# A change to a kernel

A Trainium2 kernel in raw Bass. Each change is traced through the code before it is run; then its result is given, and at the end why.

## The inputs

From the reference program:

~~~python
kernel_name = 'mk_seq_preln_d2_jaxref_r8_4c7b14'
~~~

The reference program's inputs, by name, type and shape:

~~~text
L0_attn_z: float32 [4, 1024, 128]
L0_attn_W_qkv: float32 [384, 128]
L0_ffn_w_gate: float32 [352, 128]
L0_ffn_w_up: float32 [352, 128]
L0_ffn_w_down: float32 [128, 352]
L1_attn_w_qkv: float32 [384, 128]
L1_attn_w_out: float32 [128, 128]
L1_attn_b_out: float32 [128]
L1_ffn_router_w: float32 [128, 8]
L1_ffn_w1: float32 [8, 128, 512]
L1_ffn_w2: float32 [8, 512, 128]
L1_ffn_bias: float32 [1, 1, 128]
~~~

## The kernel

This version passes the check below. Parts that the changes do not touch are left out, as marked.

~~~python
from contextlib import ExitStack
import numpy as np
import concourse.bass as bass
from concourse import mybir
F32 = mybir.dt.float32
BF16 = mybir.dt.bfloat16
I32 = mybir.dt.int32
U32 = mybir.dt.uint32
ALU = mybir.AluOpType
ACT = mybir.ActivationFunctionType
AX = mybir.AxisListType
B, N, D = 4, 1024, 128
H, DH = 16, 8
P = 128
TOK = B * N
T = TOK // P
TB = N // P
CH = 512
NCH = TOK // CH
TC = CH // P
HG = 4
G = B * H // HG
VH = DH + 1
VW = 32
# ... lines 25 to 27 left out
SCALE = float(DH) ** -0.5
I = 352
FC = [(0, 128), (128, 128), (256, 96)]
QB = 16
E = 8
F = 512
FE = F // P
CAP = TOK // E
SLOTS = 2 * E * CAP
ROW = D + 3
WHO = D + 2
# ... lines 39 to 45 left out
class Chain:
    def __init__(self, engine, sem):
        self.engine, self.sem, self.n = engine, sem, 0
    def inc(self, instruction):
        self.n += 1
        instruction.then_inc(self.sem, 1)
        return self.n
    def link(self, instruction):
        self.engine.wait_ge(self.sem, self.inc(instruction))
def bc(ap, n):
    return ap.unsqueeze(2).broadcast_to([ap.shape[0], ap.shape[1], n])
class Program:
    def __init__(self, nc, ctx):
        self.nc, self.ctx = nc, ctx
        self.X = ctx.enter_context(nc.sbuf_tensor("X", [P, T, D], F32))
# ... lines 61 to 68 left out
        self.taken = nc.dram_tensor("tokens_taken", [SLOTS, ROW], F32, kind="Internal").ap()
        self.made = [nc.dram_tensor(f"tokens_made{k}", [TOK, D], F32, kind="Internal").ap() for k in range(2)]
class FfnWeights:
    def __init__(self, p, c):
        nc = p.nc
        def sb(name, shape):
            return c.enter_context(nc.sbuf_tensor(name, shape, F32))
# ... lines 76 to 81 left out
        self.s_w = c.enter_context(nc.semaphore("ffn_weights_loaded"))
# ... lines 83 to 111 left out
        ch = self.steps
# ... lines 113 to 130 left out
def load_phase(p, x, fw, w_gate, w_up, w_down):
    nc = p.nc
    with ExitStack() as c:
        s_x = [c.enter_context(nc.semaphore(f"batch_loaded{b}")) for b in range(B)]
        s_c = c.enter_context(nc.semaphore("constants_made"))
# ... lines 136 to 178 left out
def project_phase(p, w_qkv, stacks, fw):
# ... lines 180 to 182 left out
    RING = 3
    STORES = 5
    with ExitStack() as c:
        def sb(name, shape, dt=F32):
            return c.enter_context(nc.sbuf_tensor(tag + name, shape, dt))
        def sem(name):
            return c.enter_context(nc.semaphore(name))
        mv, rstd = sb("mv", [P, T, 2]), sb("rstd", [P, T])
        xn, xt = sb("xn", [P, T, D]), sb("xt", [P, TOK])
        raw, w = sb("raw", [P, 3, D]), sb("w", [P, 3, D])
        rest = sb("rest", [P, RING, CH])
# ... lines 194 to 196 left out
        s_std, s_d = sem("std_taken"), sem("dve_steps")
# ... lines 198 to 200 left out
        s_w, s_wt, s_wk = sem("weights_loaded"), sem("weights_turned"), sem("weights_kept")
# ... lines 202 to 206 left out
        U = len(units)
# ... lines 208 to 215 left out
        def _(pe):
# ... lines 217 to 220 left out
            def bank(u):
                if u >= 2:
                    pe.wait_ge(s_tk, u - 1)
                return psT[u % 2]
# ... lines 225 to 343 left out
class Plain(Values):
    CLEARS = 6
    SETS = 3
    def __init__(self, p, c, values):
# ... lines 348 to 352 left out
        self.rest = [[c.enter_context(nc.sbuf_tensor(f"plain_rest{n}_{i}", [P, HG // 2, N], BF16))
# ... lines 354 to 391 left out
        for to, src in self.top_copies(g):
            sp.dma_start(to, src).then_inc(self.s_lt[g % self.SETS], 16)
    def load_rests(self, sp, g):
        for to, src in self.rest_copies(g):
# ... lines 396 to 425 left out
def softmax_phase(p, stacks, rotary, fw):
# ... lines 427 to 431 left out
    RING = 3
# ... lines 433 to 438 left out
        for half in range(HALVES):
# ... lines 440 to 450 left out
    with ExitStack() as c:
        def sb(name, shape, dt=F32):
            return c.enter_context(nc.sbuf_tensor(name, shape, dt))
        def sem(name):
            return c.enter_context(nc.semaphore(name))
# ... lines 456 to 461 left out
        rd, y = sb("rden", [P, TB * HG]), sb("quotients", [P, TB * HG, DH])
        psS = [c.enter_context(nc.psum_tensor(f"psS{i}", [P, CH], F32)) for i in range(RING)]
        psM = [c.enter_context(nc.psum_tensor(f"psM{i}", [P, 2, CH], F32)) for i in range(2)]
        psO = c.enter_context(nc.psum_tensor("psO", [P, CH], F32))
        s_sh = sem("shift_loaded")
        s_s, s_e = sem("scores_made"), sem("exps_done")
        s_av, s_ev = sem("halves_summed"), sem("sums_kept")
# ... lines 469 to 477 left out
        def _(pe):
# ... lines 479 to 501 left out
            def two_scores(g, half, i):
                cq, j = half // TB, half % TB
# ... lines 504 to 515 left out
            def av(g, half, part):
                n = g * HALVES + half
                cq, j = half // TB, half % TB
# ... lines 519 to 549 left out
            def earlier(g, half, part):
# ... lines 551 to 575 left out
        def _(act):
# ... lines 577 to 581 left out
            for g in range(G):
                for half in range(HALVES):
# ... lines 584 to 586 left out
                    for i, h in enumerate(HEADS):
                        u = n * HG + i
                        act.wait_ge(s_s, u + 1)
                        act.activation(pr[n % SLOTS_P][:, h, :], psS[u % RING][:, :], ACT.Exp,
                                       scale=SCALE).then_inc(s_e, 1)
# ... lines 592 to 597 left out
        def _(dve):
# ... lines 599 to 626 left out
            def merge(g):
                n = use["merge", g, 0]
                b, hg = g // HG, g % HG
                ps = psM[n % 2][:, :, :].rearrange("p e (x w) -> p (e x) w", w=VW)
# ... lines 631 to 637 left out
                xs = p.X[:, b * TB:(b + 1) * TB, hg * HG * DH:(hg + 1) * HG * DH]
                dve.tensor_tensor(xs, xs, y[:, :, :].rearrange("p (t h) d -> p t (h d)", t=TB), ALU.add).then_inc(s_mg, 1)
# ... lines 640 to 674 left out
WIDE = [(0, [[(0, 0)], [(1, 0), (3, CH - P)]]),
# ... lines 676 to 680 left out
NDEN = HG * TB
QUAD_ORDER = [("wide", 0), ("lone", 0), ("wide", 1), ("wide", 2), ("wide", 3), ("lone", 1)]
def causal_order():
    seq, d = [], 0
# ... lines 685 to 691 stand in the diff
    at, free = {}, 0
    for i, num in enumerate(NUMS):
        kind, n, h = num
        if kind == "wide" and h < HG - 1:
            continue
        free = max(free, seq.index(num) + 3)
# ... lines 698 to 702 left out
    ch.link(dve.tensor_reduce(amax, v, AX.X, ALU.max, apply_absolute_value=True))
# ... lines 704 to 715 left out
def paced(tasks, banks, kept, patient=()):
    left, done, order = list(tasks), {}, []
    names = {t[0] for t in left}
    vector, bank, now = 0.0, [0.0] * banks, 0.0
    while left:
        best = None
        for t in left:
            label, kind, cost, needs, first = t
            if any(x in names and x not in done for x in needs):
                continue
            ready = max([first] + [done[x] for x in needs if x in done])
            if kind == "slot":
                at = max(ready, min(bank))
                begin = max(vector, at + REACH)
            elif kind == "vector":
                at = begin = max(ready, vector)
            else:
                at = begin = ready
            key = begin - (URGENT if label[0] == "m" and ready <= vector else 0.0) + (PATIENT if label in patient else 0.0)
            if best is None or key < best[0]:
                best = (key, begin, at, t)
        _, begin, at, t = best
        label, kind, cost, needs, first = t
        while kept and kept[0] <= begin:
            kept.pop(0)
            if kind != "other":
                begin += 0.75 / UNIT
        end = begin + (cost / UNIT if kind != "pause" else cost)
        if kind in ("slot", "vector"):
            vector = end
        if kind == "slot":
            bank[bank.index(min(bank))] = end + 0.5
        done[label] = end
        if label[0] != "send":
            now = max(now, at)
        if label[0] == "d" and banks == 1:
            order.append((now, ("d_head",) + label[1:]))
            now += 1.0
        order.append((begin if label[0] == "send" else now, label))
        left.remove(t)
    return sorted(order, key=lambda x: x[0])
def middle_tasks(n, U):
    tasks = [(("norm", n, "f"), "vector", 3.8, [("s", n - 1, 1, 1), ("v", n - 1, 1)], 0.0)]
    for c in range(2):
        tasks.append((("apply", n, "f", c), "vector", 1.4, [("norm", n, "f")], 0.0))
        tasks.append((("round_x", n, c), "vector", 5.0, [("apply", n, "f", c)], 0.0))
        tasks.append((("x", n, c), "slot", 0.7, [("round_x", n, c)], 0.0))
    for t in range(TB):
        tasks.append((("g", n, t), "slot", 0.5, [("x", n, t // TC)], 0.0))
    tasks.append((("silu", n), "other", 6.0, [("g", n, t) for t in range(TB)], 0.0))
    for t in range(TB):
        tasks.append((("u", n, t), "slot", 0.5, [("silu", n)], 0.0))
        if t % 2:
            tasks.append((("round_h", n, t // 2), "vector", 7.0, [("u", n, t), ("u", n, t - 1)], 0.0))
    for c in range(2):
        for t in range(c * TC, (c + 1) * TC):
            tasks.append((("h", n, t), "slot", 0.55, [("round_h", n, t // 2), ("d", n, c - 1)], 0.0))
        tasks.append((("d", n, c), "slot", 0.7, [("h", n, t) for t in range(c * TC, (c + 1) * TC)], 0.0))
        tasks.append((("stats", n, c), "vector", 1.2, [("d", n, c)], 0.0))
    tasks.append((("norm", n, "p"), "vector", 3.8, [("stats", n, 0), ("stats", n, 1)], 0.0))
    for c in range(2):
        tasks.append((("apply", n, "p", c), "vector", 1.4, [("norm", n, "p")], 0.0))
        tasks.append((("px", n, c), "slot", 0.7, [("apply", n, "p", c)], 0.0))
    earlier = []
    for c in range(2):
        for k in range(2):
            tasks.append((("a", n, c, k), "slot", 2.5, [("px", n, c)] + earlier, 0.0))
            tasks.append((("s", n, c, k), "slot", 3.0, [("a", n, c, k)], 0.0))
            earlier = [("s", n, c, k)]
        tasks.append((("v", n, c), "slot", 0.7, [("px", n, c)], 0.0))
    last = [("s", n, c, k) for c in range(2) for k in range(2)] + [("v", n, c) for c in range(2)]
# ... lines 787 to 814 stand in the diff
                            send[:, b % 2, i, :], None, bounds_check=SLOTS - 1, oob_is_err=False).then_inc(s_sent[k][b % 2], 16)
def late_phase(p, fw, stacks, send, slots, experts, s_sent, rotary, w_qkv, w_out, b_out, router):
    nc = p.nc
    seq = causal_order()
    sums = causal_sums(seq)
    U = len(seq)
# ... lines 821 to 827 stand in the diff
    kept = sorted(g * U + u for g in range(G) for u in after)
    merge_at = max(after) - U + 2.0
    tasks, patient = [], set()
# ... lines 831 to 844 stand in the diff
        n0 = len(bank_of)
        for _, label in plan:
            if label[0] in SLOT_KINDS:
                k = len(bank_of)
# ... lines 849 to 851 left out
                earlier.append(max((x for x in range(k) if bank_of[x] == bank_of[k]), default=None))
    LEAD_SLOTS = sum(1 for _, x in plans[0] if x[0] in SLOT_KINDS)
    by_act, kept_at, counts = set(), {}, {"dve": 0, "act": 0}
    for label, k in use.items():
# ... lines 856 to 858 left out
        engine = "act" if act_keeps else "dve"
        counts[engine] += 1
        kept_at[label] = (engine, counts[engine])
    slot_label = list(use)
    lead_kept = {e: max(kept_at[x][1] for x in slot_label[:LEAD_SLOTS] if kept_at[x][0] == e) for e in ("act", "dve")}
    rows_at, units, hq_at = {}, [], {}
    for plan in plans:
        for _, label in plan:
            if label[0] == "round_x":
                rows_at["x", label[1], label[2]] = len(rows_at) + 1
            if label[0] == "apply" and label[2] != "f":
                rows_at["px" if label[2] == "p" else "rt", label[1], label[3]] = len(rows_at) + 1
            if label[0] in ("a", "s"):
                units.append(label)
# ... lines 873 to 878 stand in the diff
        def sem(name):
            return c.enter_context(nc.semaphore(name))
        values = sb("late_values", [P, 2 * HG, TB, HG * DH])
        pr = [sb(f"cprobs{i}", [P, HG, 2, CH]) for i in range(2)]
        ex = [sb(f"exps{i}", [P, 2, CH], BF16) for i in range(EX)]
        O = [sb(f"rotary_sums{i}", [P, N]) for i in range(2)]
        den = sb("den", [P, G * NDEN])
# ... lines 886 to 894 left out
        rest = area[:, 2 * CH:4 * CH].rearrange("p (b n) -> p b n", b=2)
        PART = PARTS * CH // 2
        part = [x.bitcast(BF16).rearrange("p (j n) -> p j n", j=PARTS) for x in (
            area[:, 4 * CH:4 * CH + PART], ht_area[:, 0:PART], ht_area[:, PART:2 * PART])]
        w = sb("l_w", [P, 5, D])
# ... lines 900 to 906 stand in the diff
        top, total = sb("r_top", [P, TB]), sb("r_total", [P, TB])
        lg, e = sb("r_logits", [P, TB, E]), sb("r_ex", [P, TB, E])
        best, which = sb("r_best", [P, TB, 8]), sb("r_which", [P, TB, 8], U32)
        whichf = sb("r_whichf", [P, 2, TB])
        hot, before = sb("r_hot", [P, 2, TB, E]), sb("r_before", [P, 2, TB, E])
        taken, pos, full = sb("r_taken", [P, 2, E]), sb("r_pos", [P, 2, TB]), sb("r_full", [P, 2, TB])
        psS = [c.enter_context(nc.psum_tensor(f"cpsS{i}", [P, 2, CH], F32)) for i in range(3)]
        psO = c.enter_context(nc.psum_tensor("cpsO", [P, CH], F32))
        psB = c.enter_context(nc.psum_tensor("cpsB", [P, CH], F32))
        banks = [psB[:, :]] + [psS[i][:, j, :] for i in range(3) for j in range(2)]
        raw = y[:, 0:4, :]
        s_f, s_kd, s_ka = sem("banks_filled"), sem("banks_kept_by_dve"), sem("banks_kept_by_act")
        s_d, s_rows, s_si, s_hq = sem("dve_steps"), sem("rows_ready"), sem("gates_made"), sem("hidden_quantised")
        s_y, s_p1, s_p2 = sem("quotients_ready"), sem("part1_made"), sem("part2_made")
        s_st = [sem(f"parts_stored{i}") for i in range(STORES)]
        s_vk, s_sub, s_ex = sem("values_kept"), sem("logits_shifted"), sem("choice_exps_done")
        s_hot, s_slot, s_c, s_who = sem("choices_made"), sem("slots_made"), sem("constants_made"), sem("token_numbers_made")
        s_w, s_tab, s_wt, s_wk = sem("weights_loaded"), sem("tables_loaded"), sem("weights_turned"), sem("weights_kept")
        s_s, s_e = sem("cscores_made"), sem("cexps_done")
        s_av, s_ev, s_oz = sem("chunks_summed"), sem("csums_kept"), sem("psO_cleared")
# ... lines 927 to 929 left out
        def bank(label):
            return banks[bank_of[use[label]]]
        def wait_kept(engine, label):
            by, count = kept_at[label]
# ... lines 934 to 939 stand in the diff
        def _(pe):
            begun = set()
            def part_of(g, cq, j, h, out):
                a = first_column(cq, j)
                kr, qr = stacks.stacks[3][g % 2], stacks.stacks[2][g % 2]
                diagonal = j >= TC * cq
                ins = pe.matmul(out, kr[:, h, j * P:(j + 1) * P], qr[:, h, cq * CH + a:(cq + 1) * CH],
# ... lines 947 to 951 left out
            def scores(g, u):
                n = g * U + u
                kind, x, y_ = seq[u]
                if n >= 3:
                    pe.wait_ge(s_e, n - 2)
# ... lines 957 to 962 left out
                elif kind == "wide":
                    cq, halves = WIDE[x]
# ... lines 965 to 973 left out
            def chunk_sum(g, kind, x, chunk):
                if kind == "wide":
                    cq, halves = WIDE[x]
                    parts = halves[chunk]
                    last = place[kind, x, HG - 1]
                else:
                    cq, parts, last = x, [(TC * x + 2, 0)], place[kind, x, 0]
                pe.wait_ge(s_e, g * U + last + 1)
                if (kind, x, chunk) == ("wide", 0, 0):
                    pe.wait_ge(stacks.s_v, g + 1)
                if chunk == 0 and kind == "wide" and x < 2 and (g or x):
                    pe.wait_ge(s_ev, g * 2 + x)
# ... lines 986 to 999 left out
            def fill(label):
# ... lines 1001 to 1005 left out
                if earlier[use[whole]] is not None and whole not in begun:
                    wait_kept(pe, slot_label[earlier[use[whole]]])
# ... lines 1008 to 1011 left out
                if kind in ("x", "px", "rt"):
                    pe.wait_ge(s_rows, rows_at[label])
# ... lines 1014 to 1028 left out
                elif kind in ("a", "s"):
                    cc, k = label[2:]
                    wait_kept(pe, ("px", n, cc))
                    ins = pe.matmul(to[:, :], w[:, k if kind == "a" else 3 + k, :], xt[:, cc * CH:(cc + 1) * CH],
                                    start=True, stop=True)
                elif kind == "v":
                    wait_kept(pe, ("px", n, label[2]))
                    for i in range(TC):
# ... lines 1037 to 1043 stand in the diff
                elif kind == "fy":
                    pe.wait_ge(s_y, 2 * n + label[2] + 1)
                    for i in range(TC):
                        ins = pe.transpose(to[:, i * P:(i + 1) * P], y[:, label[2] * TC + i, :], p.ident[:, :])
                elif kind == "fo":
                    wait_kept(pe, ("fy", n, label[2]))
                    for i in range(TC):
                        ins = pe.matmul(to[:, i * P:(i + 1) * P], yt[:, i * P:(i + 1) * P], wo[:, :], start=True, stop=True)
                elif kind == "l":
                    wait_kept(pe, ("rt", n, label[2]))
# ... lines 1054 to 1064 stand in the diff
            pe.wait_ge(fw.s_wq, 2)
            for j, (at, width) in enumerate(FC):
                ins = pe.transpose(banks[1][0:width, j * P:(j + 1) * P], fw.rawd[:, at:at + width], p.ident[:, :])
            ins.then_inc(s_wt, 1)
            for k in range(2):
                for j, (at, width) in enumerate(FC):
                    ins = pe.transpose(banks[2 + k][:, at:at + width], fw.raw[0:width, 3 * k + j, :], p.ident[0:width, 0:width])
                ins.then_inc(s_wt, 1)
            pe.wait_ge(s_w, 16 * 4)
            for t in range(4):
                ins = pe.transpose(banks[4][:, t * P:(t + 1) * P], raw[:, t, :], p.ident[:, :])
            ins.then_inc(s_wt, 1)
# ... lines 1077 to 1080 left out
            pe.wait_ge(s_kd, lead_kept["dve"])
# ... lines 1082 to 1097 left out
            pe.wait_ge(s_e, G * U)
# ... lines 1099 to 1101 left out
        def _(act):
            def keep_weights():
                act.wait_ge(s_wt, 1)
                act.activation(wd[:, 0:2, :], banks[1][:, 0:2 * P].rearrange("p (c d) -> p c d", c=2), ACT.Copy).then_inc(s_wk, 1)
                last = FC[2][1]
                act.activation(wd[0:last, 2, :], banks[1][0:last, 2 * P:3 * P], ACT.Copy).then_inc(s_wk, 1)
                for k in range(2):
                    act.wait_ge(s_wt, k + 2)
                    act.activation(wg[:, k, :], banks[2 + k][:, 0:I], ACT.Copy).then_inc(s_wk, 1)
                act.wait_ge(s_wt, 4)
# ... lines 1112 to 1120 left out
                act.activation(wo[:, :], banks[4][:, 3 * D:4 * D], ACT.Copy).then_inc(s_wk, 1)
            def work(label):
                kind, n = label[:2]
                if kind == "silu" and n:
# ... lines 1125 to 1132 stand in the diff
                        cc = label[2]
                        if kind == "px":
                            wait_read(act, ("u", n, cc * TC + TC - 1))
                        act.activation(xt[:, cc * CH:(cc + 1) * CH], bank(label), ACT.Copy).then_inc(s_ka, 1)
                    elif kind == "g":
                        act.activation(gate[:, label[2], :], bank(label)[:, 0:I], ACT.Silu).then_inc(s_ka, 1)
                    else:
                        t = label[2]
                        if t >= TC:
                            wait_read(act, ("d", n, t // TC - 1))
                        act.activation(ht[:, t % HTS, :, :], bank(label)[:, 0:3 * P].rearrange("p (c d) -> p c d", c=3),
                                       ACT.Copy).then_inc(s_ka, 1)
            def exps(g, u):
# ... lines 1146 to 1157 stand in the diff
                older, other = QUAD_ORDER[quad - 2], g if quad >= 2 else g - 1
                if y_ == 0 and other >= 0:
                    act.wait_ge(s_av, other * SUMS + done[older[0], older[1], 1 if older[0] == "wide" else 0])
                act.wait_ge(s_s, n + 1)
                if kind == "wide":
                    act.activation(pr[quad % 2][:, y_, :, :], psS[n % 3][:, :, :], ACT.Exp, scale=SCALE).then_inc(s_e, 1)
                else:
                    act.activation(pr[quad % 2][:, :, 0, 0:LONE],
                                   psS[n % 3][:, :, :].rearrange("p b (h n) -> p (b h) n", n=LONE), ACT.Exp,
                                   scale=SCALE).then_inc(s_e, 1)
# ... lines 1168 to 1171 left out
            for g in range(G):
                for u in range(U):
                    exps(g, u)
                    while todo and todo[0][0] <= g * U + u:
                        work(todo.pop(0)[1])
            for _, label in todo:
                work(label)
            for _, label in plans[2]:
                work(label)
        @block.vector
# ... lines 1182 to 1190 stand in the diff
                for i, t in enumerate(ts):
                    ch.inc(dve.bn_aggr(mv[:, i, :], p.stats[:, t, :]))
                dve.wait_ge(s_d, ch.n)
                ch.link(dve.tensor_scalar(ve[:, :], mv[:, :, 1], EPS, None, ALU.add))
                ch.link(dve.tensor_scalar(rstd[:, :].bitcast(I32), ve[:, :].bitcast(I32), -0.5, RSQRT_BITS, ALU.mult, ALU.add))
                ch.link(dve.tensor_scalar(ve[:, :], ve[:, :], -0.5, None, ALU.mult))
                for _ in range(3):
                    ch.link(dve.tensor_tensor(tmp[:, :], rstd[:, :], rstd[:, :], ALU.mult))
                    ch.link(dve.tensor_tensor(tmp[:, :], tmp[:, :], ve[:, :], ALU.mult))
                    ch.link(dve.scalar_tensor_tensor(rstd[:, :], tmp[:, :], 1.5, rstd[:, :], ALU.add, ALU.mult))
            def apply(n, kind, cc):
                mv, rstd = means[kind == "r"], stds[kind == "r"]
# ... lines 1203 to 1218 left out
                else:
                    ins.then_inc(s_rows, 1)
# ... lines 1221 to 1224 left out
            def round_rows(n, cc):
# ... lines 1226 to 1230 left out
                dve.tensor_tensor(rows, rows, bc(amax[:, 0:nb], QB), ALU.mult).then_inc(s_rows, 1)
                applied.append((n, "x", cc))
                rounded.append((s_rows, len(applied)))
            def round_hidden(n, i):
                after_last_round()
                dve.wait_ge(s_kd, max(kept_at["u", n, 2 * i][1], kept_at["u", n, 2 * i + 1][1]))
                rows = gate[:, 2 * i:2 * i + 2, :].rearrange("p t (n q) -> p (t n) q", q=QB)
                ch.link(round_fp4(dve, ch, rows, amax[:, :], rs[:, :], magic[:, :].rearrange("p (n q) -> p n q", q=QB)))
                dve.tensor_tensor(rows, rows, bc(amax[:, :], QB), ALU.mult).then_inc(s_hq, 1)
                rounded.append((s_hq, hq_at[n, i]))
            def add_rows(n, cc, label):
                xs = p.X[:, n * TB + cc * TC:n * TB + (cc + 1) * TC, :].rearrange("p t d -> p (t d)")
                dve.tensor_tensor(xs, xs, bank(label), ALU.add).then_inc(s_kd, 1)
# ... lines 1244 to 1246 left out
            def two_parts(u, src, release):
# ... lines 1248 to 1256 left out
                else:
                    ins.then_inc(s_kd, 1)
                    dve.wait_ge(s_kd, release)
                dve.tensor_copy(at[:, 1, :], rest[:, u % 2, :]).then_inc(s_p1, 1)
            def plain_unit(label):
# ... lines 1262 to 1264 left out
                ch.link(dve.tensor_tensor(rot[:, :], bank(label), tab[:, 0, at:at + CH], ALU.mult))
                two_parts(unit_at[label], bank(label), kept_at[label][1])
            def turned_unit(label):
                n, cc, k = label[1:]
                at = cc * CH
                dve.tensor_tensor(rot2[:, :], bank(label), tab[:, 1, at:at + CH], ALU.mult).then_inc(s_kd, 1)
                dve.wait_ge(s_kd, kept_at[label][1])
                ch.link(dve.tensor_tensor(rot[:, :], rot[:, :], rot2[:, :], ALU.add))
                two_parts(unit_at[label], rot[:, :], None)
# ... lines 1274 to 1290 stand in the diff
                dve.tensor_tensor(to, src, r, ALU.mult).then_inc(s_kd, 1)
# ... lines 1292 to 1349 stand in the diff
                    round_rows(n, label[2])
                elif kind == "round_h":
                    round_hidden(n, label[2])
                elif kind == "stats":
                    dve.wait_ge(s_kd, kept_at["d", n, label[2]][1])
# ... lines 1355 to 1371 stand in the diff
                        else:
                            wait_read(dve, ("v", n - 1, cc))
                            wait_read(dve, ("s", n - 1, cc, 1))
                        dve.tensor_copy(xt[:, cc * CH:(cc + 1) * CH], bank(label)).then_inc(s_kd, 1)
                    elif kind == "g":
# ... lines 1377 to 1379 left out
                        dve.tensor_copy(gate[:, cc, :], bank(label)[:, 0:I]).then_inc(s_kd, 1)
                    elif kind == "u":
# ... lines 1382 to 1385 left out
                        dve.tensor_tensor(gate[:, cc, :], gate[:, cc, :], bank(label)[:, 0:I], ALU.mult).then_inc(s_kd, 1)
                    elif kind == "h":
                        if cc >= TC:
                            wait_read(dve, ("d", n, 0))
                        dve.tensor_copy(ht[:, cc % HTS, :, :], bank(label)[:, 0:3 * P].rearrange("p (c d) -> p c d", c=3)
                                        ).then_inc(s_kd, 1)
# ... lines 1392 to 1397 left out
                    elif kind == "v":
# ... lines 1399 to 1401 left out
                        dve.tensor_copy(values[:, at:at + HG, cc * TC:(cc + 1) * TC, :].rearrange("p g t w -> p t g w"),
                                        bank(label).rearrange("p (t g w) -> p t g w", t=TC, g=HG)).then_inc(s_kd, 1)
                        if cc == 1:
                            dve.wait_ge(s_kd, kept_at[label][1])
                            dve.engine_nop().then_inc(s_vk, 1)
                    elif kind in ("fy", "rt"):
# ... lines 1408 to 1410 left out
                        dve.tensor_copy(to[:, :], bank(label)).then_inc(s_kd, 1)
                    else:
                        dve.tensor_copy(lg[:, cc * TC:(cc + 1) * TC, :].rearrange("p t e -> p (t e)"),
                                        bank(label)[:, 0:TC * E]).then_inc(s_kd, 1)
            def keep(g, cq):
                dve.wait_ge(s_av, g * SUMS + done["lone", cq, 0])
# ... lines 1417 to 1439 left out
        def _(pool):
# ... lines 1441 to 1455 left out
            pool.memset(send[:, :, :, WHO:ROW], 1.0e9).then_inc(s_zm, 1)
# ... lines 1457 to 1467 left out
            def work(label):
                kind, n = label[:2]
                if kind in ("a", "s"):
                    u = unit_at[label]
                    pool.wait_ge(s_p1, u + 1)
                    pool.tensor_tensor(part[u % STORES][:, 2, :], rest[:, u % 2, :], part[u % STORES][:, 1, :],
                                       ALU.subtract).then_inc(s_p2, 1)
# ... lines 1475 to 1478 left out
                elif kind == "send":
                    k, i = label[2:]
                    if k == 0 and i == 0:
                        if n >= 2:
                            for kk in range(2):
                                pool.wait_ge(s_sent[kk][n % 2], 16 * TB * (n // 2))
# ... lines 1485 to 1491 stand in the diff
            pool.wait_ge(s_zs, 128)
            todo = list(plans[1])
            for g in range(G):
                for u in range(U):
                    if u == FILL_AT and (g + 1) % HG and g:
                        fill_values(g + 1)
                    while todo and todo[0][0] <= g * U + u:
# ... lines 1499 to 1504 left out
        def _(sp):
            sp.dma_start(raw[:, 0:3, :], w_qkv.rearrange("(t p) d -> p t d", p=P)).then_inc(s_w, 16)
            sp.dma_start(raw[:, 3, :], w_out).then_inc(s_w, 16)
            sp.dma_start(bias[:, :], b_out.unsqueeze(0).broadcast_to([P, D])).then_inc(s_w, 16)
            sp.dma_start(rw[:, :], router).then_inc(s_w, 16)
# ... lines 1510 to 1512 left out
            def work(label):
# ... lines 1514 to 1521 left out
                elif kind == "load":
# ... lines 1523 to 1527 left out
                    else:
                        sp.wait_ge(s_s, (n * HG - 1) * U)
# ... lines 1530 to 1550 left out
        self.half = E // 2
# ... lines 1552 to 1565 left out
def expert_phase(p, send, slots, experts, s_sent, bias, out):
# ... lines 1567 to 1570 left out
    with ExitStack() as c:
        def sb(name, shape, dt=F32):
            return c.enter_context(nc.sbuf_tensor(name, shape, dt))
        def sem(name):
            return c.enter_context(nc.semaphore(name))
# ... lines 1576 to 1605 left out
        def _(sp):
# ... lines 1607 to 1624 left out
            for k in range(2):
                all_scattered(k)
                mv = p.made[k].rearrange("(t p) d -> p t d", p=P)
# ... lines 1628 to 1683 left out
        def _(dve):
# ... lines 1685 to 1696 left out
            def add(k, b):
                dve.wait_ge(s_bk[b], 16 * (k + 1))
                dve.wait_ge(s_x, 1 + k * B)
                xs = p.X[:, b * TB:(b + 1) * TB, :]
# ... lines 1701 to 1714 left out
def build(nc, ins, outs):
    (z, w_qkv0, w_gate, w_up, w_down, w_qkv1, w_out, b_out, router, w1, w2, bias, cos, sin) = ins
    with ExitStack() as ctx:
        p = Program(nc, ctx)
        s_sent = [[ctx.enter_context(nc.semaphore(f"choice{k}_sent{i}")) for i in range(2)] for k in range(2)]
        with ExitStack() as c0:
# ... lines 1721 to 1728 left out
            send = c0.enter_context(nc.sbuf_tensor("sent_rows", [P, 2, TB, ROW], F32))
            slots = c0.enter_context(nc.sbuf_tensor("slots", [P, 2, T], U32))
# ... lines 1731 to 1750 left out
    ins = [nc.dram_tensor(n, a.shape, mybir.dt.from_np(a.dtype), kind="ExternalInput").ap() for n, a in arrays.items()]
# ... lines 1752 to 1755 left out
~~~

## The check

Each version is built for the chip and then run in the instruction-level simulator with its race detector on. The run must end, and the outputs must be finite and agree with the reference within bounds. A version can fail by a data race, a semaphore race, a deadlock, NaN or inf, wrong values, a read of memory that it has not written, or a refusal by the build. The simulator fills memory that was never written with NaN and refuses most reads of bytes that still belong to an earlier tile. The race detector takes semaphore waits and drains, with what follows from them, as order. Queue order serves between TensorE's matmuls and transposes, except in the row-tile case below; on another engine it does not order a compute instruction's write after an earlier compute instruction's read, whatever the distance. It also counts as data races, when nothing orders them, two engines on one PSUM bank and 32-partition quadrant, reads included; two matmuls from different row tiles of one tiling mode into one bank and quadrant; and two Pool instructions in which different Q7 cores both read or both write the same 16 partitions, the cores being counted from each operand's start partition. A wait on an engine's compute instruction covers its earlier compute instructions. Most reads of SBUF or PSUM bytes last written under another tensor's name are refused, padding included.

## Change 1, to the kernel above

~~~diff
--- before.py
+++ after.py
@@ -685,7 +685,7 @@
     for i, num in enumerate(NUMS):
         seq.append(num)
         upto = (i + 1) * NDEN // len(NUMS)
-        seq += [("den", x // TB, x % TB) for x in range(d, upto)]
+        seq += [("den", x % HG, x // HG) for x in range(d, upto)]
         d = upto
     return seq
 def causal_sums(seq):
@@ -787,28 +787,36 @@
     first = (n * HG - 1) * U + 1.0 if n else 0.0
     tasks.append((("load", n), "other", 0.5, last, first))
     return tasks
-def merge_tasks(g, first):
-    return [(("m", g, half), "slot", 0.9, [("m", g, half - 1), ("fy", g // HG - 1, half)], first) for half in range(2)]
+def merge_tasks(g, first, halves=(0, 1)):
+    return [(("m", g, half), "slot", 0.9, [("m", g, half - 1), ("fy", g // HG - 1, half)], first) for half in halves]
+def bias_task(n):
+    return [(("bias", n), "vector", 1.3, [("apply", n, "p", 0), ("apply", n, "p", 1)], 0.0)]
 def choice_tasks(b, first):
     tasks = []
     for c in range(2):
         tasks.append((("fy", b, c), "slot", 0.7, [("m", b * HG + HG - 1, c), ("fo", b, c - 1)], first))
-        tasks.append((("fo", b, c), "slot", 0.7, [("fy", b, c)], first))
-        tasks.append((("stats_out", b, c), "vector", 1.8, [("fo", b, c)], first))
-    tasks.append((("norm", b, "r"), "vector", 3.8, [("stats_out", b, 0), ("stats_out", b, 1), ("ps", b - 1)], first))
-    for c in range(2):
-        tasks.append((("apply", b, "r", c), "vector", 1.4, [("norm", b, "r")], first))
-    for c in range(2):
-        tasks.append((("rt", b, c), "slot", 0.7, [("apply", b, "r", c), ("l", b, c - 1)], first))
-        tasks.append((("l", b, c), "slot", 0.2, [("rt", b, c)], first))
-    tasks.append((("top", b), "vector", 0.5, [("l", b, 0), ("l", b, 1)], first))
-    tasks.append((("choice_exp", b), "other", 2.5, [("top", b)], first))
-    tasks.append((("choose", b), "vector", 8.0, [("choice_exp", b)], first))
-    tasks.append((("ps", b), "slot", 3.0, [("choose", b)], first))
-    earlier = [("ps", b)]
-    for k, i in [(k, i) for k in range(2 if b < B - 1 else 1) for i in range(TB)]:
-        tasks.append((("send", b, k, i), "other", 3.0 if b < B - 1 else 0.2, earlier, first))
-        earlier = [("send", b, k, i)]
+        tasks.append((("fo", b, c), "slot", 0.7, [("fy", b, c), ("bias", b)], first))
+        tasks.append((("stats_out", b, c), "vector", 1.2, [("fo", b, c)], first))
+    share = 1.0 if b < B - 1 else 0.6
+    earlier = ("ps", b - 1)
+    for cs in [(0, 1)] if b < B - 1 else [(0,), (1,)]:
+        of = (b,) if b < B - 1 else (b,) + cs
+        norm = ("norm", b, "r") + of[1:]
+        tasks.append((norm, "vector", 3.8 * share, [("stats_out", b, c) for c in cs] + [earlier], first))
+        for c in cs:
+            tasks.append((("apply", b, "r", c), "vector", 1.4, [norm], first))
+        for c in cs:
+            tasks.append((("rt", b, c), "slot", 0.7, [("apply", b, "r", c), ("l", b, c - 1)], first))
+            tasks.append((("l", b, c), "slot", 0.2, [("rt", b, c)], first))
+        tasks.append((("top",) + of, "vector", 0.5, [("l", b, c) for c in cs], first))
+        tasks.append((("choice_exp",) + of, "other", 2.5, [("top",) + of], first))
+        tasks.append((("choose",) + of, "vector", 8.0 * share, [("choice_exp",) + of], first))
+        earlier = ("ps",) + of
+        tasks.append((earlier, "slot", 3.0, [("choose",) + of], first))
+        last = earlier
+        for k, i in [(k, i) for k in range(2 if b < B - 1 else 1) for c in cs for i in range(c * TC, (c + 1) * TC)]:
+            tasks.append((("send", b, k, i), "other", 3.0 if b < B - 1 else 0.2, [last], first))
+            last = ("send", b, k, i)
     return tasks
 def send_row(p, pool, send, slots, b, k, i, s_sent):
     pool.indirect_dma_start(p.taken[:, :], bass.IndirectOffsetOnAxis(ap=slots[:, k, b * TB + i:b * TB + i + 1], axis=0),
@@ -821,7 +829,7 @@
     place = {s: i for i, s in enumerate(seq)}
     done = {x: i + 1 for i, (_, x) in enumerate(sorted(sums.items()))}
     SUMS = len(done)
-    made = [place["den", d // TB, d % TB] for d in range(NDEN)]
+    made = [place["den", d % HG, d // HG] for d in range(NDEN)]
     EX, STORES, HTS = 2, 3, TC
     LOAD, v, s_ld = stacks.LOAD, stacks.v, stacks.s_ld
     after = {max(u for u, x in sums.items() if x == ("lone", cq, 0)) + 1: cq for cq in range(2)}
@@ -831,14 +839,20 @@
     for b in range(B):
         if b:
             tasks += middle_tasks(b, U)
+        tasks += bias_task(b)
         for g in range(b * HG, min((b + 1) * HG, G - 1)):
             tasks += merge_tasks(g, (g + 1) * U + merge_at)
         if b < B - 1:
             choice = choice_tasks(b, (b + 1) * HG * U + merge_at)
             tasks += choice
             patient |= {t[0] for t in choice if t[0][0] not in ("fy", "fo")}
-    plans = [paced(middle_tasks(0, U), 7, []), paced(tasks, 1, kept, patient)]
-    plans.append(paced(merge_tasks(G - 1, 0.0) + choice_tasks(B - 1, 0.0), 7, []))
+    first_half = (G - 1) * U + 2.0 + max(place["den", HG - 1, TC - 1], *[u for u, cq in after.items() if cq == 0])
+    last = merge_tasks(G - 1, first_half, (0,)) + choice_tasks(B - 1, first_half)
+    body = paced(tasks + [t for t in last if "send" in t[0] or ("norm", B - 1, "r", 1) not in t[3] and t[0][-1] == 0], 1, kept, patient)
+    plans = [paced(middle_tasks(0, U), 7, []), [x for x in body if x[0] < G * U - 4.0]]
+    given = {x for _, x in plans[1]}
+    rest = [t for t in tasks + last + merge_tasks(G - 1, 0.0, (1,)) if t[0] not in given]
+    plans.append(paced([t[:4] + (0.0,) for t in rest], 7, []))
     SLOT_KINDS = ("x", "g", "u", "h", "d", "px", "a", "s", "v", "m", "fy", "fo", "rt", "l", "ps")
     use, bank_of, earlier = {}, [], []
     for i, plan in enumerate(plans):
@@ -873,6 +887,7 @@
             if label[0] == "round_h":
                 hq_at[label[1:]] = len(hq_at) + 1
     unit_at = {x: i for i, x in enumerate(units)}
+    choice_at = {x: i + 1 for i, x in enumerate([label[1:] for plan in plans for _, label in plan if label[0] == "choose"])}
     with ExitStack() as c:
         def sb(name, shape, dt=F32):
             return c.enter_context(nc.sbuf_tensor(name, shape, dt))
@@ -900,7 +915,7 @@
         y, yt, rt = sb("l_y", [P, TB, D]), sb("l_yt", [P, CH]), sb("l_rt", [P, CH])
         wo, bias, rw = sb("l_wo", [P, D]), sb("l_bias", [P, D]), sb("l_router", [P, E])
         means, stds = [sb(f"l_mv{i}", [P, TB, 2]) for i in range(2)], [sb(f"l_rstd{i}", [P, TB]) for i in range(2)]
-        ve, tmp = sb("l_ve", [P, TB]), sb("l_tmp", [P, TB])
+        l_ve, l_tmp = sb("l_ve", [P, TB]), sb("l_tmp", [P, TB])
         rd = sb("l_rden", [P, NDEN])
         tri, ones = sb("r_tri", [P, P]), sb("r_ones", [P, P])
         ids_i, ids = sb("r_ids_i", [P, E], I32), sb("r_ids", [P, E])
@@ -934,6 +949,8 @@
             engine.wait_ge(s_ka if by == "act" else s_kd, count)
         def wait_read(engine, label):
             engine.wait_ge(s_f, use[label] + 1)
+        def tiles_in(label):
+            return slice(label[2] * TC, (label[2] + 1) * TC) if label[2:] else slice(0, TB)
         def tiles_of(n, c):
             return range(n * TB + c * TC, n * TB + (c + 1) * TC)
         @block.tensor
@@ -1037,7 +1054,7 @@
                         t = label[2] * TC + i
                         ins = pe.matmul(to[:, i * P:(i + 1) * P], xt[:, t * P:(t + 1) * P], w[:, 2, :], start=True, stop=True)
                 elif kind == "m":
-                    pe.wait_ge(s_ev, 2 * (n + 1))
+                    pe.wait_ge(s_ev, 2 * n + label[2] + 1)
                     for i in range(TC):
                         t = label[2] * TC + i
                         ins = pe.transpose(to[:, i * P:(i + 1) * P], O[n % 2][:, t * P:(t + 1) * P], p.ident[:, :])
@@ -1054,11 +1071,12 @@
                     for i in range(TC):
                         ins = pe.matmul(to[:, i * E:(i + 1) * E], rt[:, i * P:(i + 1) * P], rw[:, :], start=True, stop=True)
                 else:
-                    pe.wait_ge(s_hot, n + 1)
+                    pe.wait_ge(s_hot, choice_at[label[1:]])
                     pe.wait_ge(s_c, 5)
-                    flat = 2 * TB * E
-                    pe.matmul(to[:, 0:flat], tri[:, :], hot[:, :, :, :].rearrange("p k t e -> p (k t e)"), start=True, stop=False)
-                    ins = pe.matmul(to[:, 0:flat], ones[:, :], before[:, :, :, :].rearrange("p k t e -> p (k t e)"),
+                    tiles = tiles_in(label)
+                    out = to[:, 0:2 * (tiles.stop - tiles.start) * E].rearrange("p (k x) -> p k x", k=2)
+                    pe.matmul(out, tri[:, :], hot[:, :, tiles, :].rearrange("p k t e -> p k (t e)"), start=True, stop=False)
+                    ins = pe.matmul(out, ones[:, :], before[:, :, tiles, :].rearrange("p k t e -> p k (t e)"),
                                     start=False, stop=True)
                 ins.then_inc(s_f, 1)
             pe.wait_ge(s_oz, 1 + len(banks))
@@ -1125,8 +1143,9 @@
                     wait_kept(act, ("g", n, TB - 1))
                     act.activation(gate[:, :, :], gate[:, :, :], ACT.Silu).then_inc(s_si, 1)
                 elif kind == "choice_exp":
-                    act.wait_ge(s_sub, n + 1)
-                    act.activation(e[:, :, :], e[:, :, :], ACT.Exp).then_inc(s_ex, 1)
+                    act.wait_ge(s_sub, choice_at[label[1:]])
+                    mine = e[:, tiles_in(label), :]
+                    act.activation(mine, mine, ACT.Exp).then_inc(s_ex, 1)
                 elif label in by_act:
                     act.wait_ge(s_f, use[label] + 1)
                     if kind in ("x", "px"):
@@ -1146,12 +1165,12 @@
                 kind, x, y_ = seq[u]
                 n = g * U + u
                 if kind == "den":
-                    d = x * TB + y_
+                    d = y_ * HG + x
                     if g * NDEN + d >= EX:
                         act.wait_ge(s_e, made[(d - EX) % NDEN] + (g if d >= EX else g - 1) * U + 1)
                     act.wait_ge(s_s, n + 1)
-                    at = g * NDEN + y_ * HG + x
-                    act.activation(ex[y_ % EX][:, :, :], psS[n % 3][:, :, :], ACT.Exp, scale=SCALE,
+                    at = g * NDEN + d
+                    act.activation(ex[d % EX][:, :, :], psS[n % 3][:, :, :], ACT.Exp, scale=SCALE,
                                    accum_out=den[:, at:at + 1]).then_inc(s_e, 1)
                     return
                 quad = QUAD_ORDER.index((kind, x))
@@ -1182,9 +1201,10 @@
         def _(dve):
             ch = Chain(dve, s_d)
             applied, rounded = [], []
-            def norm(n, kind):
-                ts = range(n * TB, (n + 1) * TB)
-                mv, rstd = means[kind == "r"], stds[kind == "r"]
+            def norm(n, kind, tiles=slice(0, TB)):
+                ts = range(n * TB, (n + 1) * TB)[tiles]
+                mv, rstd = means[kind == "r"][:, tiles, :], stds[kind == "r"][:, tiles]
+                ve, tmp = l_ve[:, tiles], l_tmp[:, tiles]
                 if applied:
                     dve.wait_ge(s_rows, len(applied))
                 dve.wait_ge(s_d, ch.n)
@@ -1274,17 +1294,17 @@
             def merge(label):
                 g, half = label[1:]
                 b, hg = g // HG, g % HG
-                if half == 0:
-                    dve.wait_ge(s_e, (g + 1) * U)
-                    if g:
-                        dve.wait_ge(s_kd, kept_at["m", g - 1, 1][1])
-                    else:
-                        dve.wait_ge(s_wt, 4)
-                    ch.link(dve.reciprocal(rd[:, :], den[:, g * NDEN:(g + 1) * NDEN]))
+                dve.wait_ge(s_e, g * U + place["den", HG - 1, (half + 1) * TC - 1] + 1)
+                if g:
+                    dve.wait_ge(s_kd, kept_at["m", g - 1, half][1])
+                elif half == 0:
+                    dve.wait_ge(s_wt, 4)
+                mine = slice(half * TC * HG, (half + 1) * TC * HG)
+                ch.link(dve.reciprocal(rd[:, mine], den[:, g * NDEN + mine.start:g * NDEN + mine.stop]))
                 if b and hg == 0:
                     wait_read(dve, ("fy", b - 1, half))
                 dve.wait_ge(s_f, use[label] + 1)
-                r = rd[:, half * TC * HG:(half + 1) * TC * HG].rearrange("p (t h) -> p t h", h=HG).unsqueeze(3).broadcast_to(
+                r = rd[:, mine].rearrange("p (t h) -> p t h", h=HG).unsqueeze(3).broadcast_to(
                     [P, TC, HG, DH])
                 src = bank(label).rearrange("p (t h w) -> p t h w", t=TC, w=VW)[:, :, :, 0:DH]
                 to = y[:, half * TC:(half + 1) * TC, hg * HG * DH:(hg + 1) * HG * DH].rearrange("p t (h d) -> p t h d", d=DH)
@@ -1292,58 +1312,66 @@
                 if hg == HG - 1:
                     dve.wait_ge(s_kd, kept_at[label][1])
                     dve.engine_nop().then_inc(s_y, 1)
+            def add_bias(b):
+                dve.wait_ge(s_w, 16 * 4)
+                dve.wait_ge(s_rows, len(applied))
+                xs = p.X[:, b * TB:(b + 1) * TB, :]
+                ch.link(dve.tensor_tensor(xs, xs, bias[:, :].unsqueeze(1).broadcast_to([P, TB, D]), ALU.add))
             def stats_out(b, cc):
                 dve.wait_ge(s_kd, kept_at["fo", b, cc][1])
-                dve.wait_ge(s_w, 16 * 4)
-                xs = p.X[:, b * TB + cc * TC:b * TB + (cc + 1) * TC, :]
-                ch.link(dve.tensor_tensor(xs, xs, bias[:, :].unsqueeze(1).broadcast_to([P, TC, D]), ALU.add))
                 stats_of(b, cc)
-            def shift_logits(b):
-                dve.wait_ge(s_kd, kept_at["l", b, 1][1])
-                ch.link(dve.tensor_reduce(top[:, :], lg[:, :, :], AX.X, ALU.max))
-                dve.tensor_tensor(e[:, :, :], lg[:, :, :], bc(top[:, :], E), ALU.subtract).then_inc(s_sub, 1)
-            def choose(b):
-                dve.wait_ge(s_ex, b + 1)
-                ch.link(dve.tensor_reduce(total[:, :], e[:, :, :], AX.X, ALU.add))
-                ch.link(dve.reciprocal(total[:, :], total[:, :]))
-                ch.link(dve.tensor_tensor(e[:, :, :], e[:, :, :], bc(total[:, :], E), ALU.mult))
-                for t in range(TB):
+            def shift_logits(label):
+                b, tiles = label[1], tiles_in(label)
+                dve.wait_ge(s_kd, kept_at["l", b, (label[2:] or (1,))[0]][1])
+                ch.link(dve.tensor_reduce(top[:, tiles], lg[:, tiles, :], AX.X, ALU.max))
+                dve.tensor_tensor(e[:, tiles, :], lg[:, tiles, :], bc(top[:, tiles], E), ALU.subtract).then_inc(s_sub, 1)
+            def choose(label):
+                b, tiles = label[1], tiles_in(label)
+                lo, hi = tiles.start, tiles.stop
+                dve.wait_ge(s_ex, choice_at[label[1:]])
+                ch.link(dve.tensor_reduce(total[:, tiles], e[:, tiles, :], AX.X, ALU.add))
+                ch.link(dve.reciprocal(total[:, tiles], total[:, tiles]))
+                ch.link(dve.tensor_tensor(e[:, tiles, :], e[:, tiles, :], bc(total[:, tiles], E), ALU.mult))
+                for t in range(lo, hi):
                     ch.inc(dve.max(best[:, t, :], e[:, t, :]))
                 dve.wait_ge(s_d, ch.n)
-                for t in range(TB):
+                for t in range(lo, hi):
                     ch.inc(dve.max_index(which[:, t, :], best[:, t, :], e[:, t, :]))
                 dve.wait_ge(s_d, ch.n)
-                ch.inc(dve.tensor_copy(send[:, b % 2, :, D:WHO], best[:, :, 0:2]))
-                ch.link(dve.tensor_copy(whichf[:, :, :], which[:, :, 0:2].rearrange("p t k -> p k t")))
+                ch.inc(dve.tensor_copy(send[:, b % 2, tiles, D:WHO], best[:, tiles, 0:2]))
+                ch.link(dve.tensor_copy(whichf[:, :, tiles], which[:, tiles, 0:2].rearrange("p t k -> p k t")))
                 dve.wait_ge(s_c, 5)
                 for k in range(2):
-                    ch.inc(dve.tensor_tensor(hot[:, k, :, :], ids[:, :].unsqueeze(1).broadcast_to([P, TB, E]),
-                                             bc(whichf[:, k, :], E), ALU.is_equal))
+                    ch.inc(dve.tensor_tensor(hot[:, k, tiles, :], ids[:, :].unsqueeze(1).broadcast_to([P, hi - lo, E]),
+                                             bc(whichf[:, k, tiles], E), ALU.is_equal))
                 if b == 0:
                     ch.link(dve.memset(before[:, :, 0, :], 0.0))
+                elif lo == 0:
+                    ch.link(dve.tensor_copy(before[:, :, 0, :], taken[:, :, :]))
                 else:
-                    ch.link(dve.tensor_copy(before[:, :, 0, :], taken[:, :, :]))
-                for t in range(1, TB + 1):
+                    dve.wait_ge(s_d, ch.n)
+                for t in range(lo + 1, hi + 1):
                     to = before[:, :, t, :] if t < TB else taken[:, :, :]
                     ch.link(dve.tensor_tensor(to, before[:, :, t - 1, :], hot[:, :, t - 1, :], ALU.add))
                 dve.engine_nop().then_inc(s_hot, 1)
             def make_slots(label):
-                b = label[1]
+                b, tiles = label[1], tiles_in(label)
+                width = (tiles.stop - tiles.start) * E
                 dve.wait_ge(s_f, use[label] + 1)
-                flat = hot[:, :, :, :].rearrange("p k t e -> p (k t e)")
-                dve.tensor_tensor(flat, bank(label)[:, 0:2 * TB * E], flat, ALU.mult).then_inc(s_kd, 1)
+                mine = hot[:, :, tiles, :].rearrange("p k t e -> p k (t e)")
+                dve.tensor_tensor(mine, bank(label)[:, 0:2 * width].rearrange("p (k x) -> p k x", k=2), mine, ALU.mult).then_inc(s_kd, 1)
                 dve.wait_ge(s_kd, kept_at[label][1])
-                ch.link(dve.tensor_reduce(pos[:, :, :], hot[:, :, :, :], AX.X, ALU.add))
-                ch.inc(dve.tensor_scalar(full[:, :, :], pos[:, :, :], float(CAP), float(4 * SLOTS), ALU.is_ge, ALU.mult))
-                ch.inc(dve.tensor_scalar(whichf[:, 0, :], whichf[:, 0, :], float(CAP), None, ALU.mult))
-                ch.link(dve.tensor_scalar(whichf[:, 1, :], whichf[:, 1, :], float(CAP), float(E * CAP), ALU.mult, ALU.add))
-                ch.link(dve.tensor_tensor(pos[:, :, :], pos[:, :, :], full[:, :, :], ALU.add))
-                ch.link(dve.tensor_tensor(pos[:, :, :], pos[:, :, :], whichf[:, :, :], ALU.add))
-                dve.tensor_copy(slots[:, :, b * TB:(b + 1) * TB], pos[:, :, :]).then_inc(s_slot, 1)
+                ch.link(dve.tensor_reduce(pos[:, :, tiles], hot[:, :, tiles, :], AX.X, ALU.add))
+                ch.inc(dve.tensor_scalar(full[:, :, tiles], pos[:, :, tiles], float(CAP), float(4 * SLOTS), ALU.is_ge, ALU.mult))
+                ch.inc(dve.tensor_scalar(whichf[:, 0, tiles], whichf[:, 0, tiles], float(CAP), None, ALU.mult))
+                ch.link(dve.tensor_scalar(whichf[:, 1, tiles], whichf[:, 1, tiles], float(CAP), float(E * CAP), ALU.mult, ALU.add))
+                ch.link(dve.tensor_tensor(pos[:, :, tiles], pos[:, :, tiles], full[:, :, tiles], ALU.add))
+                ch.link(dve.tensor_tensor(pos[:, :, tiles], pos[:, :, tiles], whichf[:, :, tiles], ALU.add))
+                dve.tensor_copy(slots[:, :, b * TB + tiles.start:b * TB + tiles.stop], pos[:, :, tiles]).then_inc(s_slot, 1)
             def work(label):
                 kind, n = label[:2]
                 if kind == "norm":
-                    norm(n, label[2])
+                    norm(n, label[2], *[slice(cc * TC, (cc + 1) * TC) for cc in label[3:]])
                 elif kind == "apply":
                     apply(n, label[2], label[3])
                 elif kind == "round_x":
@@ -1355,17 +1383,19 @@
                     stats_of(n, label[2])
                 elif kind == "stats_out":
                     stats_out(n, label[2])
+                elif kind == "bias":
+                    add_bias(n)
                 elif kind == "top":
-                    shift_logits(n)
+                    shift_logits(label)
                 elif kind == "choose":
-                    choose(n)
+                    choose(label)
                 elif kind == "m":
                     merge(label)
                 elif kind == "ps":
                     make_slots(label)
                 elif kind in SLOT_KINDS and label not in by_act:
                     dve.wait_ge(s_f, use[label] + 1)
-                    cc = label[2]
+                    cc = label[2] if label[2:] else None
                     if kind in ("x", "px"):
                         if kind == "px":
                             wait_read(dve, ("u", n, cc * TC + TC - 1))
@@ -1485,7 +1515,8 @@
                         pool.iota(send[:, n % 2, :, WHO].bitcast(I32), pattern=[[P, TB]], base=n * N,
                                   channel_multiplier=1).then_inc(s_who, 1)
                         pool.wait_ge(s_who, n + 1)
-                        pool.wait_ge(s_slot, n + 1)
+                    if k == 0 and i % TC == 0 and (n, i // TC) in choice_at or (n,) in choice_at and k == 0 and i == 0:
+                        pool.wait_ge(s_slot, choice_at.get((n,), choice_at.get((n, i // TC))))
                     send_row(p, pool, send, slots, n, k, i, s_sent)
             for _, label in plans[0]:
                 work(label)
~~~

### Trace

1. Inventory, in diff order.
- `causal_order`, `made`, `exps`: den order becomes tile-major; touches ex, den, s_e.
- `merge_tasks`, `bias_task`, `choice_tasks`: merges selectable by half, bias as its own task on p.X, the last batch's choice split in two.
- Plans: `first_half`, `last`, `body`, `rest` move work of batch 3 into plans[1].
- `choice_at` replaces `n + 1` as the count for s_hot, s_sub, s_ex and s_slot.
- `l_ve`/`l_tmp`, `norm` with tile slices.
- PE: s_ev count per half; sliced ps matmuls.
- DVE: `merge` waits per half, `add_bias`, sliced `shift_logits`, `choose`, `make_slots`.
- Pool: the s_slot wait moves out of the `i == 0` branch.

2. Den order. `seq` now holds ("den", d % 4, d // 4), d = 0..31. In `exps`, `d = y_ * HG + x` returns the same d: d=0 gives (0,0), d=15 gives (3,3), d=31 gives (3,7). The ex slot is d % 2 and the wait is for `made[(d - EX) % NDEN]`, which is d-2, the last user of that slot. At g=1, d=0 the wait names made[30] of g=0, which also used slot 0. The den column is g*32 + tile*4 + head, as before. Closed.

3. Does `merge` read den before it is written? Half 0 waits for place of ("den", 3, 3), d=15, and reads columns 0..15. Half 1 waits for ("den", 3, 7), d=31, and reads 16..31. Both ranges are exact. The reuse of `rd[:, mine]` is covered by the s_kd wait on ("m", g-1, half), the multiply that read the same half. With g=0, half 0 still waits s_wt 4 for `raw`, which is y tiles 0..3; half 1 writes tiles 4..7. Closed.

4. PE on O: half 0 waits s_ev >= 2n+1 and reads columns 0..511, chunk 0; half 1 waits 2n+2. The chunk sums treat s_ev as two counts per group with x=0 first, so this agrees. The body of `keep` is left out.

5. Bias. `add_bias` waits s_w 64, which covers the four SP loads, and s_rows for len(applied), which covers the p-applies that read X. The chain link finishes it before the fo addition, since fo needs ("bias", b). `stats_out` still waits for fo's s_kd count. X gets the same two additions in another order. Closed.

6. Sliced `norm`, `choose` and ps for (3,0) and (3,1). For lo=4, `before[:, :, 4, :]` was written by the first half's loop at t=4, range(1,5). The added `dve.wait_ge(s_d, ch.n)` orders hot; the loop then writes 5..7 and taken. The ps output is 2 x 32 columns and the source slice has the same shape. `make_slots` of (3,0) overwrites only hot tiles 0..3 with products, while choose(3,1) uses before[4] and hot 4..7. Closed.

7. Counts. Chooses come as (0,), (1,), (2,), (3,0), (3,1), so `choice_at` is 1..5. s_slot reaches 4 after ps(3,0) and 5 after ps(3,1).

8. Which tasks of `last` enter `body`? The filter is `"send" in t[0] or (... not in t[3] and t[0][-1] == 0)`. Every send passes by the first term, so ("send",3,0,0) to ("send",3,0,7) all enter. ("ps",3,1) ends in 1 and is left out. In `choice_tasks`, `last = earlier` is reset for the second half, so ("send",3,0,4) needs only [("ps",3,1)].

9. Does `paced` hold send 4 back? The test is `x in names and x not in done`; ("ps",3,1) is not in names, so the need is ignored. Its `first` is first_half. With 16 wide and 2 lone numerators and 32 dens, U = 50. Den 15 follows the ninth numerator: `upto` is 14 after eight and 16 after nine, so place is 9+15 = 24. The chunk-0 sums follow quad 1, around the same place or earlier; the exact value is in lines left out. first_half is then about 750+2+24 = 776. G*U-4 = 796. Send 4, of kind "other", gets begin 776, and sends 5..7 follow in steps of 0.2/UNIT. All four fall into plans[1] and `given`, so `rest` does not repeat them.

10. Where is send 0? It needs ("ps",3,0), which is in names and comes after m, fy, fo, stats, norm, apply, rt, l, top, choice_exp and choose. Its time is therefore well above 776, in plans[1] or, if past 796, in plans[2]. On Pool, sends 4..7 precede sends 0..3 either way.

11. Pool at send(3,0,4): k=0, i=4, so the `k == 0 and i == 0` branch with the s_sent wait and the iota is skipped. i % 4 == 0 and (3,1) is in choice_at, so Pool waits s_slot >= 5. Can that hang? The printed DVE, PE and ACT steps up to ps(3,1) wait on no later Pool step: the value parts of batch 3 come earlier, and `fill_values` is off at g=15 since 16 % 4 = 0. So s_slot reaches 5 and Pool goes on. No deadlock shows.

12. Pool then issues four indirect DMAs that read send[:, 1, 4..7, :], WHO included. That column was last written by the iota of batch 1, so the token numbers would be 1024 + ..., not 3072 + .... The wrong owner goes with each row of those four tiles.

13. Next comes send(3,0,0). Pool waits s_sent[kk][1] >= 16*8*(3//2) = 128. Batch 1's eight sends per k already supply 128; sends 4..7 of batch 3 need s_sent[0][1] >= 192. Then `pool.iota(send[:, 1, :, WHO]...)` writes all eight tiles' WHO words. Is it ordered after the four DMAs' reads? The Trainium skill's DMA page says that the ordering an author has is the completion semaphore. The value 128 says nothing of these four, and the s_slot waits concern DVE. The write overlaps reads of tiles 4..7 with nothing between. That is a data race.

14. Last weighing. The order of steps 8 to 10 is fixed when the plan is built. It gives two faults: the iota of batch 3 writing WHO words that the DMAs of tiles 4..7 may still read, and stale token numbers in those rows. The unordered write/read pair is found by the detector during the run, before outputs are compared. A plan-time filter that put those sends past 796 would avoid both, but 776 leaves 20 steps of margin. The forecast is a data race, with wrong values behind it.

Verdict before the run: it fails with a data race (chance of passing: 8 in 100).

### Result

The version failed with a data race.

~~~text
RaceCondition: Single-core race (core 0)
WRITE(sent_rows) without proper synchronization with prior op READ(sent_rows) that updates choice0_sent1 to 144, but this WRITE only waited on choice0_sent1 >= 128. The prior op is SDMA packets on SWDGE queue 0 (qPoolDynamic) engines 0,1,2,3,4,5,6,7,8,9,10,11,12,13,14,15 (#56 on engine 0).
Prior Instruction I-22356 :  PL DMACopy out=[dt.float32@tokens_taken_set:[[131, 8192], [1, 131]]] in=[dt.float32@sent_rows_set+1572:[[2096, 128], [1, 131]], dt.uint32@slots_set+28:[[64, 128], [1, 1]], R[Pool_val_8191_22354]] queue=qPoolDynamic mode=Copy oob_is_err=False cce_op=AluOpType.bypass single_packet=False ant_dge_precooked=False  update:S[choice0_sent1]+=16
Current Instruction I-22368 :  PL Iota wait:S[choice1_sent1]>=128 out=[dt.int32@sent_rows_set+1178:[[2096, 128], [131, 8]]] pattern=[[128, 8]] base=3072 channel_multiplier=1  update:S[token_numbers_made]++1
~~~

## Trying a fix

Steps 8, 9 and 13 found this fault. I-22356 reads `sent_rows` at 1572 = 131 * 12, which is parity 1, tile 4, so it is `("send", 3, 0, 4)`. Its 144 is 128 + 16, while the iota with base 3072 waits only for 128.

~~~diff
--- before.py
+++ after.py
@@ -849,5 +849,5 @@
     first_half = (G - 1) * U + 2.0 + max(place["den", HG - 1, TC - 1], *[u for u, cq in after.items() if cq == 0])
     last = merge_tasks(G - 1, first_half, (0,)) + choice_tasks(B - 1, first_half)
-    body = paced(tasks + [t for t in last if "send" in t[0] or ("norm", B - 1, "r", 1) not in t[3] and t[0][-1] == 0], 1, kept, patient)
+    body = paced(tasks + [t for t in last if ("norm", B - 1, "r", 1) not in t[3] and t[0][-1] < (TC if t[0][0] == "send" else 1)], 1, kept, patient)
     plans = [paced(middle_tasks(0, U), 7, []), [x for x in body if x[0] < G * U - 4.0]]
     given = {x for _, x in plans[1]}
~~~

Only sends 0 to 3 of batch 3 can now enter `body`, and their need `("ps", 3, 0)` is listed there. Sends 4 to 7 fall to `rest`, behind `("ps", 3, 1)`, so the iota precedes every send of the batch and the token numbers are right. Counts of `s_slot` stay 4 and 5. The remaining risk is a second fault in the left-out bodies of `apply`, `keep` or the final plan, which the first fault could have hidden. Chance of passing: 80 in 100.

The patched version passed the check.

The patched version passed, as forecast; it was not run on a chip. The patch cures the fault: sends 4 to 7 are now planned in `rest`, where ("ps", 3, 1) is a listed need, so the iota comes before every send of batch 3. Only the too-early place of those four sends is given up. The early first half of the last batch stays in `body`. The second fault that the forecast feared did not show.

## Why change 1 failed

The rule comes from the message and the DMA skill page: a wait below a DMA's full completion count does not show that the DMA has finished. A chip could be harmed too: nothing orders the pair, and any of the sends queued first that reads before batch 3's iota lands would carry old WHO words (no value run shown).

In the passing kernel all send tasks of a batch formed one chain after `("ps", b)`, so the iota came first.

The trace in hindsight. The forecast was right. Steps 8, 9 and 13 decided it, and they hold. The result settles step 11's doubt: Pool passed the `s_slot` wait and reached the iota, so no deadlock came first. The estimate 776 in step 9 rested on the left-out NUMS and `causal_sums` lines, and step 4 on the left-out body of `keep`; the result confirms that send 4 came before the iota, not the numbers and not step 4. Step 12, and step 14 after it, state the stale token numbers as certain; on a chip they are only possible. A send that reads after batch 3's iota has landed carries the right ones, and no run showed stale ones. The patched version cannot have them, since there the iota precedes all eight sends.

To carry over. When a task list is filtered before a scheduler that ignores needs absent from the list, check that each kept task's needs are kept too, or are already met by an earlier plan. Then check that one-time work tied to the first index, such as the iota, still precedes the other indices.
